# A change to a kernel

A Trainium2 kernel in raw Bass. Each change is traced through the code before it is run; then its result is given, and at the end why.

## The inputs

From the reference program:

~~~python
kernel_name = 'mk_cond_resid_d1_seqx_r2_4d1124'
_drawn_inputs = setup_inputs
def setup_inputs(seed: int=0):
    np.random.seed(seed)
    _w = jnp.asarray
    def _rec_inputs():
        import jax
        import jax.numpy as jnp
        _rk = jax.random.key(seed)
        x = 8.748e-05 + 1 * jax.random.normal(jax.random.fold_in(_rk, 1), (8, 512, 1024), jnp.float32)
        _lenS = 512 - jax.random.randint(jax.random.fold_in(_rk, 7), (8,), 0, max(1, 512 // 4) + 1, jnp.int32)
        _lenS2 = 512 - jax.random.randint(jax.random.fold_in(_rk, 8), (8,), 0, max(1, 512 // 4) + 1, jnp.int32)
        cond_2048 = -9.80646e-05 + 1.00041 * jax.random.normal(jax.random.fold_in(_rk, 11), (8, 1024), jnp.float32)
        return (x, cond_2048)
    x, cond_2048 = _rec_inputs()
    def _L0_cond_setup():
        import jax, jax.numpy as jnp
        import numpy as np
        DT = 0.01
        EPSILON = 0.08
        ALPHA = 0.7
        BETA = 0.8
        CLAMP = 20.0
        B, T, N = (128, 128, 1024)
        def _derivative(q, p, drive, coupling, bias):
            i_couple = jnp.tanh(q) @ coupling.T
            dq = q - q ** 3 / 3.0 - p + drive + i_couple + bias
            dp = EPSILON * (q + ALPHA - BETA * p)
            return (dq, dp)
        def _rk4_step(q, p, drive, coupling, bias):
            dq1, dp1 = _derivative(q, p, drive, coupling, bias)
            dq2, dp2 = _derivative(q + 0.5 * DT * dq1, p + 0.5 * DT * dp1, drive, coupling, bias)
            dq3, dp3 = _derivative(q + 0.5 * DT * dq2, p + 0.5 * DT * dp2, drive, coupling, bias)
            dq4, dp4 = _derivative(q + DT * dq3, p + DT * dp3, drive, coupling, bias)
            q_next = q + DT / 6.0 * (dq1 + 2 * dq2 + 2 * dq3 + dq4)
            p_next = p + DT / 6.0 * (dp1 + 2 * dp2 + 2 * dp3 + dp4)
            q_next = jnp.clip(q_next, -CLAMP, CLAMP)
            p_next = jnp.clip(p_next, -CLAMP, CLAMP)
            return (q_next, p_next)
        key = jax.random.key(seed)
        k1, k2, k3, k4 = jax.random.split(key, 4)
        return {'q0': jax.random.normal(k1, (B, N), dtype=jnp.float32), 'p0': jax.random.normal(k2, (B, N), dtype=jnp.float32), 'input_drive_seq': jax.random.normal(k3, (B, T, N), dtype=jnp.float32), 'coupling': jax.random.normal(k4, (N, N), dtype=jnp.float32) * 0.01, 'bias': jnp.zeros((N,), dtype=jnp.float32)}
    _L0_cond_all = _L0_cond_setup()
    _L0_cond_in = {k: v for k, v in _L0_cond_all.items() if k in ('coupling', 'bias')}
    del _L0_cond_all
    return {'x': x, 'cond_2048': cond_2048, 'L0_cond_coupling': _L0_cond_in['coupling'], 'L0_cond_bias': _L0_cond_in['bias']}
def setup_inputs(seed=0):
    import zlib
    import numpy as np
    out = dict(_drawn_inputs(seed))
    spreads = {'L0_cond_bias': (0.0, 0.1)}
    factors = {}
    for name, (base, spread) in spreads.items():
        noise = np.random.default_rng([zlib.crc32(name.encode()), seed]).standard_normal(out[name].shape)
        drawn = base * np.exp(spread * noise) if base else spread * noise
        out[name] = jnp.asarray(drawn.astype(out[name].dtype))
    for name, factor in factors.items():
        out[name] = (out[name] * factor).astype(out[name].dtype)
    return out
~~~

## The kernel

This version passes the check below.

~~~python
from contextlib import ExitStack
import concourse.bass as bass
from concourse import mybir
F32 = mybir.dt.float32
BF16 = mybir.dt.bfloat16
ALU = mybir.AluOpType
ACT = mybir.ActivationFunctionType
AX_X = mybir.AxisListType.X
DT = 0.01
EPSILON = 0.08
ALPHA = 0.7
BETA = 0.8
CLAMP = 20.0
P = 128
STAGES = 4
LANES = 32
PARTS = 3
SHIFT = ALPHA / BETA
AHEAD = [0.5 * DT, 0.5 * DT, DT, DT / 6.0]
K = EPSILON * 0.5 * DT
SOME = 4
ROUND = 2 * SOME
def build(nc: bass.Bass, x, cond, coupling, bias, out):
    CH, B = cond.shape[1:]
    N = CH * P
    T = x.shape[0] * SOME
    ROUNDS = T // ROUND
    G = 2
    PER = CH // G
    J = P // LANES
    HALF = 512
    LOW_TO_HIGH = [(k, w) for k in range(PER) for w in range(PARTS)]
    BEFORE = 7
    assert T % ROUND == 0 and N == 2 * HALF and PARTS * B <= LANES and HALF == PER * P
    ctx = ExitStack()
    with ctx:
        def sbuf(name, shape, dtype=F32):
            return ctx.enter_context(nc.sbuf_tensor(name, shape, dtype))
        def psum(name, cols=HALF):
            return ctx.enter_context(nc.psum_tensor(name, [P, cols], F32))
        def sem(name):
            return ctx.enter_context(nc.semaphore(name))
        def state(name):
            return sbuf(name, [P, CH, B])
        bias_col = sbuf("bias_col", [P, CH])
        bias_wide = state("bias_wide")
        whole = sbuf("whole", [P, CH, J, PER, LANES])
        parts = [sbuf(f"parts{w}", [P, CH, J, PER, LANES], BF16) for w in range(PARTS)]
        rows = sbuf("rows", [P, CH, HALF])
        left = sbuf("left", [P, CH, HALF])
        act_words = [sbuf(f"act_words{i}", [P, CH, PARTS, B]) for i in range(2)]
        Q = [state(f"Q{s}") for s in range(STAGES)]
        U = state("U")
        square = [state(f"square{s}") for s in range(STAGES)]
        cubic = [state(f"cubic{s}") for s in range(STAGES)]
        base = [state(f"base{s}") for s in range(STAGES)]
        p0, p2, p3, p4, p_open = state("p0"), state("p2"), state("p3"), state("p4"), state("p_open")
        m0, m2, m3, m4 = state("m0"), state("m2"), state("m3"), state("m4")
        m_mid, m_most, m_all = state("m_mid"), state("m_most"), state("m_all")
        forced, force = state("forced"), state("force")
        ends = [state(f"ends{s}") for s in range(STAGES)]
        far_end = state("far_end")
        gain_one, gain_two, gain_three = state("gain_one"), state("gain_two"), state("gain_three")
        gain_both, gain_forced, gain = state("gain_both"), state("gain_forced"), state("gain")
        last_force = state("last_force")
        turned = sbuf("turned", [P, CH, LANES])
        current = sbuf("current", [P, PER, B])
        x_in = sbuf("x_in", [P, ROUND, CH, B])
        x_out = sbuf("x_out", [P, ROUND, CH, B])
        lanes = [psum(f"lanes{g}", PER * LANES) for g in range(G)]
        coupling_loaded, cond_loaded, bias_loaded = sem("coupling_loaded"), sem("cond_loaded"), sem("bias_loaded")
        bias_widened = sem("bias_widened")
        rows_loaded, left_made, parts_made = sem("rows_loaded"), sem("left_made"), sem("parts_made")
        x_loaded = [sem(f"x_loaded{h}") for h in range(2)]
        stored = [sem(f"stored{h}") for h in range(2)]
        out_made = sem("out_made")
        def by_stage(name):
            return [sem(f"{name}{s}") for s in range(STAGES)]
        def by_group(name):
            return [by_stage(f"{name}_{group}") for group in ("low", "high")]
        act_ready, lanes_ready = by_group("act_ready"), by_group("lanes_ready")
        rest_ready, parts_ready = by_group("rest_ready"), by_group("parts_ready")
        summed = by_stage("summed")
        lanes_turned, q_ready = by_group("lanes_turned"), by_group("q_ready")
        square_ready, cubic_ready, base_ready = by_stage("square_ready"), by_stage("cubic_ready"), by_stage("base_ready")
        q_clipped = sem("q_clipped")
        forced_ready, force_ready = sem("forced_ready"), sem("force_ready")
        ends_ready, far_end_ready = by_stage("ends_ready"), sem("far_end_ready")
        gain_one_ready, gain_two_ready, gain_three_ready = sem("gain_one_ready"), sem("gain_two_ready"), sem("gain_three_ready")
        gain_both_ready, gain_forced_ready, gain_ready = sem("gain_both_ready"), sem("gain_forced_ready"), sem("gain_ready")
        last_force_ready = sem("last_force_ready")
        m0_ready, m2_ready, m3_ready, m4_ready = sem("m0_ready"), sem("m2_ready"), sem("m3_ready"), sem("m4_ready")
        p2_ready, p3_ready, p4_ready = sem("p2_ready"), sem("p3_ready"), sem("p4_ready")
        m_mid_ready, m_most_ready, m_all_ready = sem("m_mid_ready"), sem("m_most_ready"), sem("m_all_ready")
        p_open_ready, p0_ready = sem("p_open_ready"), sem("p0_ready")
        block = ctx.enter_context(nc.Block())
        def upper(words):
            return words.bitcast(BF16)[:, 1::2]
        def of_group(tile, g):
            return tile[:, g * PER:(g + 1) * PER, :]
        @block.sync
        def _(eng):
            def load(h, k):
                eng.dma_start(x_in[:, h * SOME:(h + 1) * SOME, :, :], x[k]).then_inc(x_loaded[h], 16)
            def store(h, k):
                eng.dma_start(out[k], x_out[:, h * SOME:(h + 1) * SOME, :, :]).then_inc(stored[h], 16)
            eng.dma_start(Q[0][:, :, :], cond).then_inc(cond_loaded, 16)
            for k in range(CH):
                eng.dma_start(whole[:, k, :, :, :], coupling[:, k, 0, :, :, :]).then_inc(coupling_loaded, 16)
                eng.dma_start(rows[:, k, :], coupling[:, k, 1, :, :, :].rearrange("m j c i -> m (j c i)"))\
                   .then_inc(rows_loaded, 16)
            eng.dma_start(bias_col[:, :], bias).then_inc(bias_loaded, 16)
            for h in range(2):
                load(h, h)
            with eng.Fori(0, ROUNDS - 1) as r:
                for h in range(2):
                    eng.wait_ge(out_made, eng.snap(r * ROUND + ((h + 1) * SOME + 1)))
                    store(h, eng.snap(r * 2 + h))
                    load(h, eng.snap(r * 2 + (h + 2)))
            for h in range(2):
                eng.wait_ge(out_made, T - ROUND + (h + 1) * SOME + 1)
                store(h, 2 * (ROUNDS - 1) + h)
            for h in range(2):
                eng.wait_ge(stored[h], 16 * (ROUNDS + 1))
        @block.tensor
        def _(eng):
            def to_low(s, k):
                for j in range(J):
                    mm = eng.matmul(lanes[0][j * LANES:j * LANES + B, :], act_words[s % 2][:, k, 0, :],
                                    whole[:, k, j, :, :].rearrange("p c i -> p (c i)"),
                                    start=k == 0, stop=k == CH - 1, tile_position=(0, j * LANES))
                return mm
            def to_high(s, k, w):
                held = act_words[s % 2][:, k, :, :].rearrange("p w b -> p (w b)").bitcast(BF16)[:, 1::2]
                for j in range(J):
                    mm = eng.matmul(lanes[1][j * LANES:j * LANES + PARTS * B, :], held,
                                    parts[w][:, k, j, :, :].rearrange("p c i -> p (c i)"),
                                    start=(k, w) == (0, 0), stop=(k, w) == (CH - 1, PARTS - 1),
                                    tile_position=(0, j * LANES))
                return mm
            eng.wait_ge(coupling_loaded, 16 * CH)
            eng.wait_ge(parts_made, PARTS * CH)
            eng.wait_ge(lanes_turned[0][0], 1)
            with eng.Fori(0, T) as t:
                step = eng.snap(t + 1)
                for s in range(STAGES):
                    eng.wait_ge(act_ready[0][s], step)
                    for k in range(PER):
                        to_low(s, k)
                    eng.wait_ge(lanes_turned[1][s], step)
                    eng.wait_ge(parts_ready[0][s], step)
                    for k, w in LOW_TO_HIGH[:BEFORE]:
                        to_high(s, k, w)
                    eng.wait_ge(act_ready[1][s], step)
                    for k in range(PER, CH):
                        mm = to_low(s, k)
                    mm.then_inc(lanes_ready[0][s], 1)
                    for k, w in LOW_TO_HIGH[BEFORE:]:
                        to_high(s, k, w)
                    eng.wait_ge(parts_ready[1][s], step)
                    for k in range(PER, CH):
                        for w in range(PARTS):
                            mm = to_high(s, k, w)
                    mm.then_inc(lanes_ready[1][s], 1)
        @block.scalar
        def _(eng):
            eng.wait_ge(cond_loaded, 16)
            for g in range(G):
                eng.activation(of_group(act_words[0], g)[:, :, 0, :], of_group(Q[0], g), ACT.Tanh)\
                   .then_inc(act_ready[g][0], 1)
            eng.activation(square[0][:, :, :], Q[0][:, :, :], ACT.Square).then_inc(square_ready[0], 1)
            for k in range(CH):
                eng.wait_ge(rows_loaded, 16 * CH)
                eng.copy(parts[0][:, k, :, :, :].rearrange("p j c i -> p (j c i)"), upper(rows[:, k, :]))\
                   .then_inc(parts_made, 1)
                eng.wait_ge(left_made, k + 1)
                eng.copy(parts[1][:, k, :, :, :].rearrange("p j c i -> p (j c i)"), upper(left[:, k, :]))\
                   .then_inc(parts_made, 1)
            with eng.Fori(0, T) as t:
                step = eng.snap(t + 1)
                clips = eng.snap(step + 1)
                for s in range(STAGES):
                    after = (s + 1) % STAGES
                    made = U if s == 3 else Q[s + 1]
                    for g in range(G):
                        eng.wait_ge(q_ready[g][s], step)
                        eng.activation(of_group(act_words[after % 2], g)[:, :, 0, :], of_group(made, g), ACT.Tanh)\
                           .then_inc(act_ready[g][after], 1)
                    if s == 3:
                        eng.wait_ge(q_clipped, clips)
                    eng.activation(square[after][:, :, :], Q[after][:, :, :], ACT.Square)\
                       .then_inc(square_ready[after], 1)
        @block.gpsimd
        def _(eng):
            def count(value):
                return value if isinstance(value, int) else eng.snap(value)
            def make_forced(t):
                eng.tensor_tensor(forced[:, :, :], x_in[:, t, :, :], bias_wide[:, :, :], ALU.add)\
                   .then_inc(forced_ready, 1)
            def make_force(step):
                eng.wait_ge(forced_ready, step)
                eng.wait_ge(p0_ready, step)
                eng.tensor_tensor(force[:, :, :], forced[:, :, :], p0[:, :, :], ALU.subtract)\
                   .then_inc(force_ready, 1)
            def add_x(t):
                eng.tensor_tensor(x_out[:, t, :, :], Q[0][:, :, :], x_in[:, t, :, :], ALU.add)\
                   .then_inc(out_made, 1)
            eng.wait_ge(bias_widened, 1)
            eng.sem_inc(out_made, 1)
            for h in range(2):
                eng.sem_inc(stored[h], 16)
            eng.wait_ge(x_loaded[0], 16)
            make_forced(0)
            make_force(1)
            def take_round(r, last):
                for t in range(ROUND):
                    step = count(r * ROUND + (t + 1))
                    for g in range(G):
                        eng.wait_ge(q_ready[g][0], step)
                    eng.tensor_tensor(gain_one[:, :, :], Q[1][:, :, :], Q[0][:, :, :], ALU.subtract)\
                       .then_inc(gain_one_ready, 1)
                    for g in range(G):
                        eng.wait_ge(q_ready[g][1], step)
                    eng.tensor_tensor(gain_two[:, :, :], Q[2][:, :, :], Q[0][:, :, :], ALU.subtract)\
                       .then_inc(gain_two_ready, 1)
                    eng.wait_ge(m3_ready, step)
                    eng.tensor_tensor(m_mid[:, :, :], m2[:, :, :], m3[:, :, :], ALU.add).then_inc(m_mid_ready, 1)
                    eng.wait_ge(p4_ready, step)
                    eng.tensor_tensor(last_force[:, :, :], forced[:, :, :], p4[:, :, :], ALU.subtract)\
                       .then_inc(last_force_ready, 1)
                    next_step = count(r * ROUND + (t + 2))
                    if not (last and t == ROUND - 1):
                        after = (t + 1) % ROUND
                        if after % SOME == 0:
                            eng.wait_ge(x_loaded[after // SOME], count(r * 16 + (16 if after else 32)))
                        eng.wait_ge(last_force_ready, step)
                        make_forced(after)
                        make_force(next_step)
                    if t % SOME == 0:
                        eng.wait_ge(stored[t // SOME], count(r * 16 + 16))
                    eng.wait_ge(q_clipped, next_step)
                    add_x(t)
            with eng.Fori(0, ROUNDS - 1) as r:
                take_round(r, False)
            take_round(ROUNDS - 1, True)
        @block.vector
        def _(eng):
            for g in range(G):
                eng.memset(lanes[g][:, :], 0.0).then_inc(lanes_turned[g][0], 1)
            eng.wait_ge(bias_loaded, 16)
            eng.tensor_scalar(bias_wide[:, :, :], bias_col[:, :].unsqueeze(2).to_broadcast([P, CH, B]), SHIFT, None,
                              ALU.subtract).then_inc(bias_widened, 1)
            eng.wait_ge(cond_loaded, 16)
            eng.tensor_scalar(p0[:, :, :], Q[0][:, :, :], SHIFT, None, ALU.subtract).then_inc(p0_ready, 1)
            eng.sem_inc(q_clipped, 1)
            for k in range(CH):
                eng.wait_ge(rows_loaded, 16 * CH)
                eng.tensor_tensor(left[:, k, :], rows[:, k, :], upper(rows[:, k, :]), ALU.subtract)\
                   .then_inc(left_made, 1)
                eng.wait_ge(left_made, k + 1)
                eng.tensor_tensor(parts[2][:, k, :, :, :].rearrange("p j c i -> p (j c i)"), left[:, k, :],
                                  upper(left[:, k, :]), ALU.subtract).then_inc(parts_made, 1)
            def make_rest(g, s, count):
                words = of_group(act_words[s % 2], g)
                eng.wait_ge(act_ready[g][s], count)
                eng.tensor_tensor(words[:, :, 1, :], words[:, :, 0, :], words[:, :, 0, :].bitcast(BF16)[:, :, 1::2],
                                  ALU.subtract).then_inc(rest_ready[g][s], 1)
            def make_last(g, s, count):
                words = of_group(act_words[s % 2], g)
                eng.wait_ge(rest_ready[g][s], count)
                eng.tensor_tensor(words[:, :, 2, :], words[:, :, 1, :], words[:, :, 1, :].bitcast(BF16)[:, :, 1::2],
                                  ALU.subtract).then_inc(parts_ready[g][s], 1)
            def make_cubic(s, step):
                eng.wait_ge(square_ready[s], step)
                eng.scalar_tensor_tensor(cubic[s][:, :, :], square[s][:, :, :], -3.0, Q[s][:, :, :],
                                         ALU.add, ALU.mult).then_inc(cubic_ready[s], 1)
            def make_base(s, step):
                eng.wait_ge(cubic_ready[s], step)
                eng.wait_ge(ends_ready[s], step)
                eng.scalar_tensor_tensor(base[s][:, :, :], cubic[s][:, :, :], -AHEAD[s] / 3.0, ends[s][:, :, :],
                                         ALU.mult, ALU.add).then_inc(base_ready[s], 1)
            def make_end(end, of, far, near, ready):
                eng.scalar_tensor_tensor(end[:, :, :], of[:, :, :], far, near[:, :, :],
                                         ALU.mult, ALU.add).then_inc(ready, 1)
            def take_lanes(g, s, step):
                eng.wait_ge(lanes_ready[g][s], step)
                eng.transpose(of_group(turned, g).rearrange("p c r -> p (c r)"), lanes[g][:, :])\
                   .then_inc(lanes_turned[g][(s + 1) % STAGES], 1)
            def sum_parts(s, turns):
                eng.wait_ge(lanes_turned[1][(s + 1) % STAGES], turns)
                eng.tensor_reduce(current[:, :, :], of_group(turned, 1)[:, :, 0:PARTS * B]
                                  .rearrange("p c (w b) -> p c b w", b=B), AX_X, ALU.add).then_inc(summed[s], 1)
            def current_of(g):
                return of_group(turned, 0)[:, :, 0:B] if g == 0 else current[:, :, :]
            def add_lanes(g, s, step, turns):
                if g == 0:
                    eng.wait_ge(lanes_turned[0][(s + 1) % STAGES], turns)
                else:
                    eng.wait_ge(summed[s], step)
                eng.wait_ge(base_ready[s], step)
                made = U if s == 3 else Q[s + 1]
                eng.scalar_tensor_tensor(of_group(made, g), current_of(g), AHEAD[s],
                                         of_group(base[s], g), ALU.mult, ALU.add).then_inc(q_ready[g][s], 1)
            def make_m(m, p, q, ready):
                eng.scalar_tensor_tensor(m[:, :, :], p[:, :, :], -BETA, q[:, :, :],
                                         ALU.mult, ALU.add).then_inc(ready, 1)
            def step_p(p, m, far, ready):
                eng.scalar_tensor_tensor(p[:, :, :], m[:, :, :], far, p0[:, :, :],
                                         ALU.mult, ALU.add).then_inc(ready, 1)
            make_rest(0, 0, 1)
            make_last(0, 0, 1)
            with eng.Fori(0, T) as t:
                step = eng.snap(t + 1)
                after = eng.snap(step + 1)
                make_rest(1, 0, step)
                make_cubic(0, step)
                eng.wait_ge(force_ready, step)
                eng.wait_ge(q_clipped, step)
                make_end(ends[0], force, 0.5 * DT, Q[0], ends_ready[0])
                make_last(1, 0, step)
                make_base(0, step)
                eng.wait_ge(p0_ready, step)
                make_m(m0, p0, Q[0], m0_ready)
                take_lanes(0, 0, step)
                eng.wait_ge(m0_ready, step)
                step_p(p2, m0, K, p2_ready)
                add_lanes(0, 0, step, step)
                make_end(ends[1], m0, -0.5 * DT * K, ends[0], ends_ready[1])
                make_rest(0, 1, step)
                take_lanes(1, 0, step)
                make_last(0, 1, step)
                sum_parts(0, step)
                make_end(far_end, force, DT, Q[0], far_end_ready)
                add_lanes(1, 0, step, step)
                eng.wait_ge(p2_ready, step)
                eng.wait_ge(q_ready[1][0], step)
                make_m(m2, p2, Q[1], m2_ready)
                make_rest(1, 1, step)
                make_cubic(1, step)
                make_last(1, 1, step)
                make_base(1, step)
                eng.wait_ge(m2_ready, step)
                eng.wait_ge(far_end_ready, step)
                make_end(ends[2], m2, -DT * K, far_end, ends_ready[2])
                take_lanes(0, 1, step)
                step_p(p3, m2, K, p3_ready)
                add_lanes(0, 1, step, step)
                make_rest(0, 2, step)
                take_lanes(1, 1, step)
                make_last(0, 2, step)
                sum_parts(1, step)
                add_lanes(1, 1, step, step)
                eng.wait_ge(p3_ready, step)
                eng.wait_ge(q_ready[1][1], step)
                make_m(m3, p3, Q[2], m3_ready)
                make_rest(1, 2, step)
                make_cubic(2, step)
                make_last(1, 2, step)
                make_base(2, step)
                take_lanes(0, 2, step)
                eng.wait_ge(m3_ready, step)
                step_p(p4, m3, 2.0 * K, p4_ready)
                add_lanes(0, 2, step, step)
                eng.wait_ge(gain_one_ready, step)
                eng.wait_ge(gain_two_ready, step)
                make_end(gain_both, gain_two, 2.0, gain_one, gain_both_ready)
                make_rest(0, 3, step)
                take_lanes(1, 2, step)
                make_last(0, 3, step)
                sum_parts(2, step)
                eng.wait_ge(m_mid_ready, step)
                make_end(m_most, m_mid, 2.0, m0, m_most_ready)
                add_lanes(1, 2, step, step)
                eng.wait_ge(last_force_ready, step)
                eng.wait_ge(gain_both_ready, step)
                make_end(gain_forced, last_force, 0.5 * DT, gain_both, gain_forced_ready)
                eng.wait_ge(q_ready[1][2], step)
                eng.tensor_tensor(gain_three[:, :, :], Q[3][:, :, :], Q[0][:, :, :], ALU.subtract)\
                   .then_inc(gain_three_ready, 1)
                make_rest(1, 3, step)
                eng.wait_ge(gain_three_ready, step)
                eng.wait_ge(gain_forced_ready, step)
                eng.tensor_tensor(gain[:, :, :], gain_three[:, :, :], gain_forced[:, :, :], ALU.add)\
                   .then_inc(gain_ready, 1)
                make_cubic(3, step)
                make_last(1, 3, step)
                eng.wait_ge(gain_ready, step)
                make_end(ends[3], gain, 1.0 / 3.0, Q[0], ends_ready[3])
                eng.wait_ge(p4_ready, step)
                make_m(m4, p4, Q[3], m4_ready)
                make_base(3, step)
                take_lanes(0, 3, step)
                eng.wait_ge(m4_ready, step)
                eng.wait_ge(m_most_ready, step)
                eng.tensor_tensor(m_all[:, :, :], m_most[:, :, :], m4[:, :, :], ALU.add).then_inc(m_all_ready, 1)
                add_lanes(0, 3, step, after)
                eng.wait_ge(m_all_ready, step)
                eng.scalar_tensor_tensor(p_open[:, :, :], m_all[:, :, :], EPSILON * DT / 6.0, p0[:, :, :],
                                         ALU.mult, ALU.add).then_inc(p_open_ready, 1)
                make_rest(0, 0, after)
                eng.wait_ge(p_open_ready, step)
                eng.tensor_scalar(p0[:, :, :], p_open[:, :, :], -CLAMP - SHIFT, CLAMP - SHIFT,
                                  ALU.max, ALU.min).then_inc(p0_ready, 1)
                take_lanes(1, 3, step)
                make_last(0, 0, after)
                sum_parts(3, after)
                add_lanes(1, 3, step, after)
                eng.wait_ge(q_ready[1][3], step)
                eng.wait_ge(out_made, step)
                eng.tensor_scalar(Q[0][:, :, :], U[:, :, :], -CLAMP, CLAMP,
                                  ALU.max, ALU.min).then_inc(q_clipped, 1)
_INS = ["x", "cond_2048", "L0_cond_coupling", "L0_cond_bias"]
def kernel(**inputs):
    import numpy as np
    import concourse.bacc as bacc
    from concourse.bass_utils import run_bass_kernel_spmd
    nc = bacc.Bacc("TRN2", target_bir_lowering=False, num_devices=1)
    x = inputs["x"]
    B, T, N = x.shape
    CH = N // P
    G, J = 2, P // LANES
    PER = CH // G
    laid = {
        "x": x.reshape(B, T // SOME, SOME, CH, P).transpose(1, 4, 2, 3, 0),
        "cond_2048": inputs["cond_2048"].reshape(B, CH, P).transpose(2, 1, 0),
        "L0_cond_coupling": inputs["L0_cond_coupling"].reshape(G, PER, J, LANES, CH, P).transpose(5, 4, 0, 2, 1, 3),
        "L0_cond_bias": inputs["L0_cond_bias"].reshape(CH, P).transpose(1, 0),
    }
    arrays = {f"in_{name}": np.ascontiguousarray(laid[name]) for name in _INS}
    aps = [nc.dram_tensor(name, a.shape, mybir.dt.from_np(a.dtype), kind="ExternalInput").ap()
           for name, a in arrays.items()]
    out = nc.dram_tensor("out", laid["x"].shape, F32, kind="ExternalOutput").ap()
    build(nc, *aps, out)
    result = run_bass_kernel_spmd(nc, [arrays], core_ids=[0]).results[0]["out"]
    return np.ascontiguousarray(result.transpose(4, 0, 2, 3, 1).reshape(B, T, N))
~~~

## The check

Each version is built for the chip and then run in the instruction-level simulator with its race detector on. The run must end, and the outputs must be finite and agree with the reference within bounds. A version can fail by a data race, a semaphore race, a deadlock, NaN or inf, wrong values, a read of memory that it has not written, or a refusal by the build. The simulator fills memory that was never written with NaN and refuses most reads of bytes that still belong to an earlier tile. The race detector takes semaphore waits and drains, with what follows from them, as order. Queue order serves between TensorE's matmuls and transposes, except in the row-tile case below; on another engine it does not order a compute instruction's write after an earlier compute instruction's read, whatever the distance. It also counts as data races, when nothing orders them, two engines on one PSUM bank and 32-partition quadrant, reads included; two matmuls from different row tiles of one tiling mode into one bank and quadrant; and two Pool instructions in which different Q7 cores both read or both write the same 16 partitions, the cores being counted from each operand's start partition. A wait on an engine's compute instruction covers its earlier compute instructions. Most reads of SBUF or PSUM bytes last written under another tensor's name are refused, padding included.

## Change 1, to the kernel above

~~~diff
--- before.py
+++ after.py
@@ -67,7 +67,8 @@
         current = sbuf("current", [P, PER, B])
         x_in = sbuf("x_in", [P, ROUND, CH, B])
         x_out = sbuf("x_out", [P, ROUND, CH, B])
-        lanes = [psum(f"lanes{g}", PER * LANES) for g in range(G)]
+        lanes = [psum(f"lanes{g}") for g in range(G)]
+        q_end = [psum("q_end_low"), psum("q_end_high")]
         coupling_loaded, cond_loaded, bias_loaded = sem("coupling_loaded"), sem("cond_loaded"), sem("bias_loaded")
         bias_widened = sem("bias_widened")
         rows_loaded, left_made, parts_made = sem("rows_loaded"), sem("left_made"), sem("parts_made")
@@ -84,6 +85,7 @@
         lanes_turned, q_ready = by_group("lanes_turned"), by_group("q_ready")
         square_ready, cubic_ready, base_ready = by_stage("square_ready"), by_stage("cubic_ready"), by_stage("base_ready")
         q_clipped = sem("q_clipped")
+        q_kept, u_ready = by_stage("q_kept"), sem("u_ready")
         forced_ready, force_ready = sem("forced_ready"), sem("force_ready")
         ends_ready, far_end_ready = by_stage("ends_ready"), sem("far_end_ready")
         gain_one_ready, gain_two_ready, gain_three_ready = sem("gain_one_ready"), sem("gain_two_ready"), sem("gain_three_ready")
@@ -98,6 +100,8 @@
             return words.bitcast(BF16)[:, 1::2]
         def of_group(tile, g):
             return tile[:, g * PER:(g + 1) * PER, :]
+        def end_of(g):
+            return q_end[g][:, 0:PER * B].rearrange("p (c b) -> p c b", b=B)
         @block.sync
         def _(eng):
             def load(h, k):
@@ -126,14 +130,14 @@
         def _(eng):
             def to_low(s, k):
                 for j in range(J):
-                    mm = eng.matmul(lanes[0][j * LANES:j * LANES + B, :], act_words[s % 2][:, k, 0, :],
+                    mm = eng.matmul(lanes[0][j * LANES:j * LANES + B, 0:PER * LANES], act_words[s % 2][:, k, 0, :],
                                     whole[:, k, j, :, :].rearrange("p c i -> p (c i)"),
                                     start=k == 0, stop=k == CH - 1, tile_position=(0, j * LANES))
                 return mm
             def to_high(s, k, w):
                 held = act_words[s % 2][:, k, :, :].rearrange("p w b -> p (w b)").bitcast(BF16)[:, 1::2]
                 for j in range(J):
-                    mm = eng.matmul(lanes[1][j * LANES:j * LANES + PARTS * B, :], held,
+                    mm = eng.matmul(lanes[1][j * LANES:j * LANES + PARTS * B, 0:PER * LANES], held,
                                     parts[w][:, k, j, :, :].rearrange("p c i -> p (c i)"),
                                     start=(k, w) == (0, 0), stop=(k, w) == (CH - 1, PARTS - 1),
                                     tile_position=(0, j * LANES))
@@ -181,15 +185,17 @@
                 clips = eng.snap(step + 1)
                 for s in range(STAGES):
                     after = (s + 1) % STAGES
-                    made = U if s == 3 else Q[s + 1]
                     for g in range(G):
                         eng.wait_ge(q_ready[g][s], step)
-                        eng.activation(of_group(act_words[after % 2], g)[:, :, 0, :], of_group(made, g), ACT.Tanh)\
+                        eng.activation(of_group(act_words[after % 2], g)[:, :, 0, :], end_of(g), ACT.Tanh)\
                            .then_inc(act_ready[g][after], 1)
+                        if s < 3:
+                            eng.copy(of_group(Q[after], g), end_of(g)).then_inc(q_kept[s], 1)
+                            eng.activation(of_group(square[after], g), end_of(g), ACT.Square)\
+                               .then_inc(square_ready[after], 1)
                     if s == 3:
                         eng.wait_ge(q_clipped, clips)
-                    eng.activation(square[after][:, :, :], Q[after][:, :, :], ACT.Square)\
-                       .then_inc(square_ready[after], 1)
+                        eng.activation(square[0][:, :, :], Q[0][:, :, :], ACT.Square).then_inc(square_ready[0], 1)
         @block.gpsimd
         def _(eng):
             def count(value):
@@ -215,12 +221,10 @@
             def take_round(r, last):
                 for t in range(ROUND):
                     step = count(r * ROUND + (t + 1))
-                    for g in range(G):
-                        eng.wait_ge(q_ready[g][0], step)
+                    eng.wait_ge(q_kept[0], count((r * ROUND + (t + 1)) * 2))
                     eng.tensor_tensor(gain_one[:, :, :], Q[1][:, :, :], Q[0][:, :, :], ALU.subtract)\
                        .then_inc(gain_one_ready, 1)
-                    for g in range(G):
-                        eng.wait_ge(q_ready[g][1], step)
+                    eng.wait_ge(q_kept[1], count((r * ROUND + (t + 1)) * 2))
                     eng.tensor_tensor(gain_two[:, :, :], Q[2][:, :, :], Q[0][:, :, :], ALU.subtract)\
                        .then_inc(gain_two_ready, 1)
                     eng.wait_ge(m3_ready, step)
@@ -246,7 +250,7 @@
         @block.vector
         def _(eng):
             for g in range(G):
-                eng.memset(lanes[g][:, :], 0.0).then_inc(lanes_turned[g][0], 1)
+                eng.memset(lanes[g][:, 0:PER * LANES], 0.0).then_inc(lanes_turned[g][0], 1)
             eng.wait_ge(bias_loaded, 16)
             eng.tensor_scalar(bias_wide[:, :, :], bias_col[:, :].unsqueeze(2).to_broadcast([P, CH, B]), SHIFT, None,
                               ALU.subtract).then_inc(bias_widened, 1)
@@ -270,8 +274,8 @@
                 eng.wait_ge(rest_ready[g][s], count)
                 eng.tensor_tensor(words[:, :, 2, :], words[:, :, 1, :], words[:, :, 1, :].bitcast(BF16)[:, :, 1::2],
                                   ALU.subtract).then_inc(parts_ready[g][s], 1)
-            def make_cubic(s, step):
-                eng.wait_ge(square_ready[s], step)
+            def make_cubic(s, step, halves):
+                eng.wait_ge(square_ready[s], step if s == 0 else halves)
                 eng.scalar_tensor_tensor(cubic[s][:, :, :], square[s][:, :, :], -3.0, Q[s][:, :, :],
                                          ALU.add, ALU.mult).then_inc(cubic_ready[s], 1)
             def make_base(s, step):
@@ -284,7 +288,7 @@
                                          ALU.mult, ALU.add).then_inc(ready, 1)
             def take_lanes(g, s, step):
                 eng.wait_ge(lanes_ready[g][s], step)
-                eng.transpose(of_group(turned, g).rearrange("p c r -> p (c r)"), lanes[g][:, :])\
+                eng.transpose(of_group(turned, g).rearrange("p c r -> p (c r)"), lanes[g][:, 0:PER * LANES])\
                    .then_inc(lanes_turned[g][(s + 1) % STAGES], 1)
             def sum_parts(s, turns):
                 eng.wait_ge(lanes_turned[1][(s + 1) % STAGES], turns)
@@ -298,9 +302,11 @@
                 else:
                     eng.wait_ge(summed[s], step)
                 eng.wait_ge(base_ready[s], step)
-                made = U if s == 3 else Q[s + 1]
-                eng.scalar_tensor_tensor(of_group(made, g), current_of(g), AHEAD[s],
+                eng.scalar_tensor_tensor(end_of(g), current_of(g), AHEAD[s],
                                          of_group(base[s], g), ALU.mult, ALU.add).then_inc(q_ready[g][s], 1)
+                if s == 3:
+                    eng.scalar_tensor_tensor(of_group(U, g), current_of(g), AHEAD[s],
+                                             of_group(base[s], g), ALU.mult, ALU.add).then_inc(u_ready, 1)
             def make_m(m, p, q, ready):
                 eng.scalar_tensor_tensor(m[:, :, :], p[:, :, :], -BETA, q[:, :, :],
                                          ALU.mult, ALU.add).then_inc(ready, 1)
@@ -312,8 +318,9 @@
             with eng.Fori(0, T) as t:
                 step = eng.snap(t + 1)
                 after = eng.snap(step + 1)
+                halves = eng.snap(t * 2 + 2)
                 make_rest(1, 0, step)
-                make_cubic(0, step)
+                make_cubic(0, step, halves)
                 eng.wait_ge(force_ready, step)
                 eng.wait_ge(q_clipped, step)
                 make_end(ends[0], force, 0.5 * DT, Q[0], ends_ready[0])
@@ -333,10 +340,10 @@
                 make_end(far_end, force, DT, Q[0], far_end_ready)
                 add_lanes(1, 0, step, step)
                 eng.wait_ge(p2_ready, step)
-                eng.wait_ge(q_ready[1][0], step)
+                eng.wait_ge(q_kept[0], halves)
                 make_m(m2, p2, Q[1], m2_ready)
                 make_rest(1, 1, step)
-                make_cubic(1, step)
+                make_cubic(1, step, halves)
                 make_last(1, 1, step)
                 make_base(1, step)
                 eng.wait_ge(m2_ready, step)
@@ -351,10 +358,10 @@
                 sum_parts(1, step)
                 add_lanes(1, 1, step, step)
                 eng.wait_ge(p3_ready, step)
-                eng.wait_ge(q_ready[1][1], step)
+                eng.wait_ge(q_kept[1], halves)
                 make_m(m3, p3, Q[2], m3_ready)
                 make_rest(1, 2, step)
-                make_cubic(2, step)
+                make_cubic(2, step, halves)
                 make_last(1, 2, step)
                 make_base(2, step)
                 take_lanes(0, 2, step)
@@ -374,7 +381,7 @@
                 eng.wait_ge(last_force_ready, step)
                 eng.wait_ge(gain_both_ready, step)
                 make_end(gain_forced, last_force, 0.5 * DT, gain_both, gain_forced_ready)
-                eng.wait_ge(q_ready[1][2], step)
+                eng.wait_ge(q_kept[2], halves)
                 eng.tensor_tensor(gain_three[:, :, :], Q[3][:, :, :], Q[0][:, :, :], ALU.subtract)\
                    .then_inc(gain_three_ready, 1)
                 make_rest(1, 3, step)
@@ -382,7 +389,7 @@
                 eng.wait_ge(gain_forced_ready, step)
                 eng.tensor_tensor(gain[:, :, :], gain_three[:, :, :], gain_forced[:, :, :], ALU.add)\
                    .then_inc(gain_ready, 1)
-                make_cubic(3, step)
+                make_cubic(3, step, halves)
                 make_last(1, 3, step)
                 eng.wait_ge(gain_ready, step)
                 make_end(ends[3], gain, 1.0 / 3.0, Q[0], ends_ready[3])
@@ -405,7 +412,7 @@
                 make_last(0, 0, after)
                 sum_parts(3, after)
                 add_lanes(1, 3, step, after)
-                eng.wait_ge(q_ready[1][3], step)
+                eng.wait_ge(u_ready, halves)
                 eng.wait_ge(out_made, step)
                 eng.tensor_scalar(Q[0][:, :, :], U[:, :, :], -CLAMP, CLAMP,
                                   ALU.max, ALU.min).then_inc(q_clipped, 1)
~~~

### Trace

1. The hunks in order.
- `lanes` grows to 512 fp32 columns each, and `q_end` adds two PSUM tensors of 512 columns.
- New semaphores are `q_kept[s]` and `u_ready`; the new helper `end_of(g)` is `q_end[g][:, 0:32]` seen as [P, 4, 8].
- `to_low` and `to_high` write `0:PER * LANES` of `lanes`.
- ScalarE's Tanh reads `end_of(g)`. For s < 3 it also copies `end_of(g)` into half of `Q[after]` and squares it into half of `square[after]`. For s = 3 it squares `Q[0]` whole.
- Pool waits on `q_kept[0]` and `q_kept[1]` in place of the `q_ready` pairs.
- The memset and transpose are sliced to 128 columns.
- `make_cubic` takes `halves`.
- `add_lanes` writes `end_of(g)`, and also `U` for s = 3.
- Three VectorE waits become `q_kept[s]` at `halves`, and the clip waits for `u_ready`.

2. Space and shapes. PER = 4, LANES = 32, B = 8, T = 512. Each PSUM tensor is 512 fp32, which is 2 KiB, exactly a bank; four tensors use four of the eight banks. The matmul output is 128 columns, within one bank. `end_of(g)` is [P, 4, 8], and `of_group` of `Q`, `square`, `U` and `act_words[...][:, :, 0, :]` is [P, 4, 8] too. No shape disagrees.

3. Operand legality. VectorE writes fp32 to PSUM, which the Trainium skill's PSUM page allows for 4-byte dtypes, and both tensor inputs, `current_of(g)` and `base`, lie in SBUF and start at partition 0. ScalarE reads fp32 from PSUM. Pool still reads only `Q[1]`, `Q[2]` and `Q[0]` in SBUF, so its lack of a PSUM port does not bite. The new operands are legal.

4. Are the first reads of `q_end` of written bytes? ScalarE waits `q_ready[0][0]` >= 1, incremented by the write to `end_of(0)`; the same holds for group 1. Only columns 0:32 are read and all are written. `Q[1]` is now written by `eng.copy(of_group(Q[after], g), end_of(g))`, once per group, before anything waits past `q_kept[0]` = 2. `square[1]` likewise. An fp32 copy keeps the values.

5. Counts. At t = 0, `halves` = 2; at t = 255 it is 512; at t = 511 it is 1024. `q_kept[s]`, `square_ready[1..3]` and `u_ready` each gain two per step, so they stand at 2, 512 and 1024 when the step is done. `square_ready[0]` gets one before the loop and one per step; `make_cubic(0, ...)` uses `step`, so that matches. Pool's `(r * ROUND + (t + 1)) * 2` gives 2 for r = 0, t = 0 and 1024 for r = 63, t = 7. Each semaphore has one incrementing engine, and both increments are needed for a step's value, so one cannot stand in for the other.

6. Can VectorE overwrite `q_end[0]` at stage s+1 while ScalarE still copies or squares it from stage s? The copy and Square follow the Tanh that raises `act_ready[0]`, so that semaphore alone does not cover them. Before `add_lanes(0, 1, ...)`, however, VectorE runs `make_cubic(1, step, halves)`, waiting for both Squares. The same precedes stages 2 and 3 through `make_cubic(2)` and `make_cubic(3)`. Neither a write after read nor a bank conflict remains there.

7. The same question for `q_end[1]`, whose copy and Square are last on ScalarE. `add_lanes(1, 1, ...)` also follows `make_cubic(1, step, halves)`, at 2 on the first trip, and 2 includes the group 1 Square. Stages 2 and 3 follow alike. From stage 3 to stage 0 of the next step only Tanh reads `q_end`; `make_rest(1, 0, step)` waits `act_ready[1][0]` at `step`, which the group 1 Tanh raises after the group 0 Tanh. Both groups are closed on every trip.

8. Two writes by VectorE into one `q_end[g]` at consecutive stages: the first is waited for by ScalarE, whose Square or Tanh VectorE waits for. That chain orders them.

9. Could ScalarE's new write of `Q[1]` meet last step's readers? The readers are `make_m(m2, ...)` and `make_cubic(1)` on VectorE and `gain_one` on Pool. ScalarE waits `q_ready[0][0]` at the new step, raised by a VectorE instruction later than those reads and later than the wait on `gain_one_ready`. `Q[2]` is covered through `gain_two_ready`; `Q[3]` is read only by VectorE, earlier than `q_ready[0][2]`. The `square` halves are read only by `make_cubic`, also earlier. No reader is left behind.

10. Removed waits. VectorE's wait on `q_ready[1][0]` also ordered the read of `current` before the next `sum_parts`. The replacing `q_kept[0]` >= `halves` is raised by a copy that waited `q_ready[1][0]`, so the order follows from it. Stages 1 and 2 match. Pool's removed waits ordered its rewriting of `gain_one`, `gain_two` and the rest after VectorE's reads; `q_kept` carries the same chain through ScalarE.

11. The added `U` instruction. It reads `turned` group 0, or `current`, and `base[3]` after `q_ready[g][3]` has been raised, so `q_ready` does not cover it. Could `take_lanes(0, 0)` of the next step rewrite `turned` under it? The clip waits `u_ready` >= `halves`, then raises `q_clipped`; the next trip waits `q_clipped` at `step` before any `take_lanes`. After t = 0 `q_clipped` is 2 and the second trip waits for 2. This also orders next step's `U` writes after the clip's read. What remains is group 1's `take_lanes(1, 3)` and `sum_parts(3)`, between the two `U` writes: they touch `turned` group 1 and `current`, which the group 0 write does not read.

12. The clip writes `Q[0]`. Its readers include ScalarE's Square, waited by `make_cubic(0)`; Pool's gains, waited by `gain_one_ready` and `gain_two_ready`; and `add_x`, waited by `out_made`. VectorE's own readers include `gain_three`, waited by `gain_three_ready`, and `ends[3]`, through `base_ready[3]`; `far_end` and `m0` have been waited for too. These stay in place.

13. Does anything wait in a circle? After `add_lanes(0, 0)` ScalarE does Tanh, copy and Square for group 0, then waits `q_ready[1][0]`. VectorE needs only `act_ready[0][1]` and TensorE's `lanes_ready[1][0]` before `add_lanes(1, 0)`, then waits `q_kept[0]`, which ScalarE can give. At s = 3 ScalarE does both Tanhs before waiting `q_clipped`, and the clip needs only `u_ready` and `out_made`. Every wait has a supplier ahead of it, at t = 511 as well.

14. `lanes` banks: the matmuls and transposes keep their former waits, each lane set in its own bank, and `q_end` is never touched by TensorE. Nothing new conflicts.

15. Weighing. No fault was found. The riskiest new access is VectorE's write of `q_end[1]` while ScalarE may still be copying and squaring it; `eng.wait_ge(square_ready[s], step if s == 0 else halves)` closes it. The small doubts are the builder's handling of Pool's added register counts, on which the Trainium skill does not say. The forecast is a pass.

Verdict before the run: it passes the check (chance of passing: 88 in 100).

### Result

The version passed the check. It also gave the right result on a Trainium2 chip.

## Why change 1 passed

A near version failed with a data race:

~~~text
PsumBankConflict: PSUM bank conflict (core 0): Activation READ(Q1) and the earlier DVE READ(Q1) both use PSUM bank 0, partitions 0-31, and nothing orders them: the earlier instruction is DVE instruction #39 and engine Activation is only synchronized with DVE instructions through #38.
[cut]
~~~

From that version to this one (the hunks that bear on the fault; 13 others are left out):

~~~diff
--- before.py
+++ after.py
@@ -43,6 +43,4 @@
         def state(name):
             return sbuf(name, [P, CH, B])
-        def wide_psum(name):
-            return ctx.enter_context(nc.psum_tensor(name, [P, CH, B], F32))
         bias_col = sbuf("bias_col", [P, CH])
         bias_wide = state("bias_wide")
@@ -52,6 +50,6 @@
         left = sbuf("left", [P, CH, HALF])
         act_words = [sbuf(f"act_words{i}", [P, CH, PARTS, B]) for i in range(2)]
-        Q = [state("Q0")] + [wide_psum(f"Q{s}") for s in range(1, STAGES)]
-        U = wide_psum("U")
+        Q = [state(f"Q{s}") for s in range(STAGES)]
+        U = state("U")
         square = [state(f"square{s}") for s in range(STAGES)]
         cubic = [state(f"cubic{s}") for s in range(STAGES)]
@@ -70,5 +68,6 @@
         x_in = sbuf("x_in", [P, ROUND, CH, B])
         x_out = sbuf("x_out", [P, ROUND, CH, B])
-        lanes = [psum(f"lanes{g}", PER * LANES) for g in range(G)]
+        lanes = [psum(f"lanes{g}") for g in range(G)]
+        q_end = [psum("q_end_low"), psum("q_end_high")]
         coupling_loaded, cond_loaded, bias_loaded = sem("coupling_loaded"), sem("cond_loaded"), sem("bias_loaded")
         bias_widened = sem("bias_widened")
@@ -101,4 +101,6 @@
         def of_group(tile, g):
             return tile[:, g * PER:(g + 1) * PER, :]
+        def end_of(g):
+            return q_end[g][:, 0:PER * B].rearrange("p (c b) -> p c b", b=B)
         @block.sync
         def _(eng):
@@ -184,13 +186,15 @@
                 for s in range(STAGES):
                     after = (s + 1) % STAGES
-                    made = U if s == 3 else Q[s + 1]
                     for g in range(G):
                         eng.wait_ge(q_ready[g][s], step)
-                        eng.activation(of_group(act_words[after % 2], g)[:, :, 0, :], of_group(made, g), ACT.Tanh)\
+                        eng.activation(of_group(act_words[after % 2], g)[:, :, 0, :], end_of(g), ACT.Tanh)\
                            .then_inc(act_ready[g][after], 1)
+                        if s < 3:
+                            eng.copy(of_group(Q[after], g), end_of(g)).then_inc(q_kept[s], 1)
+                            eng.activation(of_group(square[after], g), end_of(g), ACT.Square)\
+                               .then_inc(square_ready[after], 1)
                     if s == 3:
                         eng.wait_ge(q_clipped, clips)
-                    eng.activation(square[after][:, :, :], Q[after][:, :, :], ACT.Square)\
-                       .then_inc(square_ready[after], 1)
+                        eng.activation(square[0][:, :, :], Q[0][:, :, :], ACT.Square).then_inc(square_ready[0], 1)
         @block.gpsimd
         def _(eng):
@@ -265,6 +275,6 @@
                 eng.tensor_tensor(words[:, :, 2, :], words[:, :, 1, :], words[:, :, 1, :].bitcast(BF16)[:, :, 1::2],
                                   ALU.subtract).then_inc(parts_ready[g][s], 1)
-            def make_cubic(s, step):
-                eng.wait_ge(square_ready[s], step)
+            def make_cubic(s, step, halves):
+                eng.wait_ge(square_ready[s], step if s == 0 else halves)
                 eng.scalar_tensor_tensor(cubic[s][:, :, :], square[s][:, :, :], -3.0, Q[s][:, :, :],
                                          ALU.add, ALU.mult).then_inc(cubic_ready[s], 1)
@@ -295,7 +303,9 @@
                     eng.wait_ge(summed[s], step)
                 eng.wait_ge(base_ready[s], step)
-                made = U if s == 3 else Q[s + 1]
-                eng.scalar_tensor_tensor(of_group(made, g), current_of(g), AHEAD[s],
+                eng.scalar_tensor_tensor(end_of(g), current_of(g), AHEAD[s],
                                          of_group(base[s], g), ALU.mult, ALU.add).then_inc(q_ready[g][s], 1)
+                if s == 3:
+                    eng.scalar_tensor_tensor(of_group(U, g), current_of(g), AHEAD[s],
+                                             of_group(base[s], g), ALU.mult, ALU.add).then_inc(u_ready, 1)
             def make_m(m, p, q, ready):
                 eng.scalar_tensor_tensor(m[:, :, :], p[:, :, :], -BETA, q[:, :, :],
@@ -330,8 +341,8 @@
                 add_lanes(1, 0, step, step)
                 eng.wait_ge(p2_ready, step)
-                eng.wait_ge(q_ready[1][0], step)
+                eng.wait_ge(q_kept[0], halves)
                 make_m(m2, p2, Q[1], m2_ready)
                 make_rest(1, 1, step)
-                make_cubic(1, step)
+                make_cubic(1, step, halves)
                 make_last(1, 1, step)
                 make_base(1, step)
~~~

The weakest place is `q_end`: VectorE writes it and ScalarE reads it three times per group, while `act_ready` is raised after the Tanh alone. `eng.wait_ge(square_ready[s], step if s == 0 else halves)` keeps it right. At 2 for the first trip it covers both Squares, and so the copies before them, ahead of the next `add_lanes`. After stage 3 only Tanh reads `q_end`, and `make_rest(1, 0, step)` waits for it.

Just as important, VectorE never reads `q_end`. It waits for `q_kept` and reads the SBUF copies.

In the near version `wide_psum` put `Q[1]` in PSUM, read by both engines. Counting VectorE's compute instructions gives 22 before the loop, `add_lanes(1, 0, ...)` as #38 and `make_m(m2, p2, Q[1], m2_ready)` as #39. That fits the message: ScalarE's `q_ready[1][0]` wait reaches #38 and nothing orders #39 against its Tanh or Square (which one is not named).

The rule, in the message and on the Trainium skill's PSUM page, is that two engines on one bank and quadrant conflict, reads included. SBUF reads of `Q[1]` are free of it. The page records such read pairs as errors with mostly wrong data on trn2; no chip run of the near version is shown.

The trace in hindsight. The forecast was right. Steps 6 and 7 decided it: they found that `act_ready` does not cover the copy and Square, and closed that with `make_cubic` at `halves`. They left unsaid that VectorE never reads `q_end`, though step 4 names ScalarE as its reader.

Step 3 is false in "Pool still reads only `Q[1]`, `Q[2]` and `Q[0]` in SBUF": Pool also reads `x_in`, `bias_wide`, `forced`, `p0`, `m2`, `m3` and `p4`, all in SBUF, so its conclusion stands.

The counts recompute: 2, 512 and 1024 for `halves`, and (63 * 8 + 8) * 2 = 1024 for Pool. The pass settles step 15's doubt about Pool's added register counts. No step rested on left-out lines.

To carry over. When values shared by two engines move into or out of PSUM, list every reader of the bank as well as every writer, and find the wait that covers each engine's last access before the other's next, reads against reads included.
